# A change to a kernel

A Trainium2 kernel in raw Bass. Each change is traced through the code before it is run; then its result is given, and at the end why.

## The inputs

From the reference program:

~~~python
kernel_name = 'mk_xattn_ffn_d2_seqx_r8_c143a3'
~~~

The reference program's inputs, by name, type and shape:

~~~text
x: float32 [2, 256, 128]
ctx_1024: float32 [2, 512, 128]
mask_BxS2_bf1: bool [2, 512]
L0_xattn_Wq: float32 [128, 128]
L0_xattn_Wk: float32 [128, 128]
L0_xattn_Wv: float32 [128, 128]
L0_xattn_Wo: float32 [128, 128]
L0_xattn_bo: float32 [128]
L0_ffn_W_router: float32 [128, 8]
L0_ffn_b_router: float32 [8]
L0_ffn_W1: float32 [8, 128, 512]
L0_ffn_b1: float32 [8, 512]
L0_ffn_W2: float32 [8, 512, 128]
L0_ffn_b2: float32 [8, 128]
L1_xattn_cos: float32 [512, 32]
L1_xattn_sin: float32 [512, 32]
L1_xattn_ln_lat_g: float32 [128]
L1_xattn_ln_lat_b: float32 [128]
L1_xattn_ln_ctx_g: float32 [128]
L1_xattn_ln_ctx_b: float32 [128]
L1_xattn_Wq: float32 [128, 1024]
L1_xattn_Wkv: float32 [128, 2048]
L1_xattn_Wo: float32 [1024, 128]
L1_xattn_bo: float32 [128]
L1_ffn_weight: float32 [128, 128]
L1_ffn_bias: float32 [128]
~~~

## The kernel

This version passes the check below. Parts that the changes do not touch are left out, as marked.

~~~python
import math
from contextlib import ExitStack
import numpy as np
import concourse.bass as bass
from concourse import mybir
P = 128
B, S, S2, D = 2, 256, 512, 128
T, C = B * S, B * S2
TT, CT = T // P, C // P
QT, KT = S // P, S2 // P
H = 16
DK0 = D // H
DK1 = 64
HALF = DK1 // 2
PAIRS = H // 2
G = H // 4
E, FF, FT = 8, 4 * D, 4
NPART = 3
ROWS = NPART * NPART * DK0
MASK_ROW = ROWS
MAX_ROW = 96
NEG = 1.0e10
EPS = 1e-5
CLIP = 11.0
RING = 8
RING1 = 6
EARLY = 1
UNITS = B * H
ONE_ONE = float(np.uint32(0x3F803F80).view(np.float32))
MAGIC = 1.5 * 2.0 ** 23
def build(nc, a, out):
    f32, f32r, bf16, u8 = mybir.dt.float32, mybir.dt.float32r, mybir.dt.bfloat16, mybir.dt.uint8
    ALU, ACT, AX = mybir.AluOpType, mybir.ActivationFunctionType, mybir.AxisListType
    ctx = ExitStack()
    with ctx:
        def sb(name, shape, dt=f32):
            return ctx.enter_context(nc.sbuf_tensor(name, shape, dt))
        def over(name, shape, dt, offset):
            return nc.alloc_sbuf_tensor_at(name, shape, dt, offset=offset)
        def next_at():
            return (nc.sbuf_base + 31) // 32 * 32
        def sem(name):
            return ctx.enter_context(nc.semaphore(name))
        k_scr = nc.dram_tensor("k_scr", (B, NPART, P, S2), bf16, kind="Internal").ap()
        q_scr = nc.dram_tensor("q_scr", (B, NPART, P, S), bf16, kind="Internal").ap()
        m_scr = nc.dram_tensor("m_scr", (NPART, C), bf16, kind="Internal").ap()
        reg_k_at = next_at()
        reg_k = sb("reg_k", [P, 8192])
        Ks = reg_k[:, :].bitcast(bf16).rearrange("p (b h t) -> p b h t", b=B, h=H)
        kst0 = over("kst0", [P, H, S2], f32r, reg_k_at)
        reg_q = sb("reg_q", [P, 4096])
        Qs = reg_q[:, :].bitcast(bf16).rearrange("p (b h t) -> p b h t", b=B, h=H)
        rk1 = reg_q[:, :].rearrange("p (g h t) -> p g h t", g=G, h=2)
        wo1 = reg_q[:, 0:PAIRS * D].rearrange("p (a d) -> p a d", a=PAIRS)
        reg_p = sb("reg_p", [P, RING * 1024])
        prob = reg_p[:, :].rearrange("p (r n) -> p r n", r=RING)
        rot = reg_p[:, :].rearrange("p (r h w n) -> p r h w n", r=G, h=2, w=2)
        kround = reg_p[:, 6144:8192].rearrange("p (r n) -> p r n", r=4)
        qz = reg_p[:, 0:512].rearrange("p (t d) -> p t d", t=TT)
        qzb = reg_p[:, 512:768].bitcast(bf16).rearrange("p (t d) -> p t d", t=TT)
        qzT = reg_p[:, 768:1024].bitcast(bf16)
        reg_z = sb("reg_z", [P, 4096])
        kf = reg_z[:, 0:1024]
        qf = reg_z[:, 1024:1536]
        res = reg_z[:, 1536:2048]
# ... lines 66 to 78 left out
        wv1 = reg_p[:, 7168:8192]
        kst1 = [over(f"kst1_{i}", [P, H // 2, S2], f32r, at) for i, at in enumerate((w1_at, w2_at))]
        v1 = sb("v1", [P, CT, H * DK1])
        v0 = sb("v0", [P, CT, H, DK0 + 1])
        ctx_tok = sb("ctx_tok", [P, CT, D])
        wq1 = ctx_tok[:, :, :].rearrange("p c d -> p (c d)")
        ctxT = sb("ctxT", [P, C])
        x = sb("x", [P, TT, D])
        xb = sb("xb", [P, TT, D])
        y = sb("y", [P, TT, D])
        yT = sb("yT", [P, T])
        l0w = sb("l0w", [P, 4, D])
        wk1_at = next_at()
        wk1 = sb("wk1", [P, 2 * G, P])
        sums = ctxT[:, :].rearrange("p (r q) -> p r q", r=4)
        half_sums = v0[:, :, :, :].rearrange("p c h d -> p (c h d)")[:, 0:2 * S].rearrange("p (k q) -> p k q", k=2)
        reg_r_at = next_at()
        reg_r = sb("reg_r", [P, 2 * S2])
        cosT, sinT = reg_r[:, 0:S2], reg_r[:, S2:2 * S2]
        qq = [over(f"qq{i}", [P, 2, 2 * S], f32r, at) for i, at in enumerate((wk1_at, reg_r_at))]
        maskb = sb("maskb", [P, C], u8)
        mask16 = sb("mask16", [16, C // 16], u8)
# ... lines 101 to 115 left out
        scr1 = sb("scr1", [P, 1])
        st = sb("st", [P, CT + TT, 6])
        mv = sb("mv", [P, CT + TT, 2])
        ve = sb("ve", [P, CT + TT])
        rstd = sb("rstd", [P, CT + TT])
        shift = sb("shift", [P, CT])
        nmax = sb("nmax", [P, 2 * B, QT * H // 2])
        maxres = sb("maxres", [H, P])
# ... lines 124 to 127 left out
        wT = rs1[0:E, :, :].rearrange("p r q -> p (r q)")
        oT0 = yT
        gt = sb("gt", [P, QT, E, E])
        eq = sb("eq", [P, QT, E, E])
# ... lines 132 to 138 left out
        st2 = [ctx.enter_context(nc.psum_tensor(f"st{i}", [P, 1024], f32)) for i in range(2)]
        b4, b5, b6, b7 = (ctx.enter_context(nc.psum_tensor(f"b{i}", [P, 512], f32)) for i in (4, 5, 6, 7))
        bank = [st2[0][:, 0:512], st2[0][:, 512:1024], st2[1][:, 0:512], st2[1][:, 512:1024],
                b4[:, :], b5[:, :], b6[:, :], b7[:, :]]
        in_x, in_w0, in_ctxT, in_mask, in_ctx, in_cols, in_wv, in_rope, in_wk, in_small, in_w1, in_w2, \
            in_wq, in_wo, in_wf = (sem("in_" + n) for n in (
                "x", "w0", "ctxT", "mask", "ctx", "cols", "wv", "rope", "wk", "small", "w1", "w2", "wq", "wo", "wf"))
        consts = sem("consts")
        pool_step = sem("pool_step")
        stats = sem("stats")
        pow_done = sem("pow_done")
        dve_step = sem("dve_step")
        normed = sem("normed")
        tr = sem("tr")
        k0_ps, q0_ps, v0_ps = sem("k0_ps"), sem("q0_ps"), sem("v0_ps")
        q0_f, v0_sb = sem("q0_f"), sem("v0_sb")
        parts = sem("parts")
        mparts = sem("mparts")
        scr_k, scr_q = sem("scr_k"), sem("scr_q")
        scr_m = sem("scr_m")
        stack = [sem(f"stack{b}") for b in range(B)]
        ctx_shift, ctx_normed = sem("ctx_shift"), sem("ctx_normed")
        ctxn = sem("ctxn")
        v1_ps, v1_sb = sem("v1_ps"), sem("v1_sb")
        mx_ps, mx_done = sem("mx_ps"), sem("mx_done")
        misc_ps, misc_done = sem("misc_ps"), sem("misc_done")
        mt_parts = sem("mt_parts")
        max_rows = [sem(f"max_rows{q}") for q in range(2 * B)]
        st_ps, st_exp = sem("st_ps"), sem("st_exp")
        clipped, summed = sem("clipped"), sem("summed")
        pv0, o0_sb = sem("pv0"), sem("o0_sb")
        yT_sb = sem("yT_sb")
        rt_lg, rt_ex, rt_w, x_b2 = sem("rt_lg"), sem("rt_ex"), sem("rt_w"), sem("x_b2")
        h_ps, h_sb, y_ps, y_acc = sem("h_ps"), sem("h_sb"), sem("y_ps"), sem("y_acc")
        rot_m, rkey_sb = sem("rot_m"), sem("rkey_sb")
        kh_sb, kl_sb = sem("kh_sb"), sem("kl_sb")
        kst_out = [[sem(f"kst{b}_out{i}") for i in range(2)] for b in range(B)]
        xbias, x_new = sem("xbias"), sem("x_new")
        q1_ps, qh_sb, ql_sb = sem("q1_ps"), sem("qh_sb"), sem("ql_sb")
        pv1, o1_sb = sem("pv1"), sem("o1_sb")
        sc_ps, sc_sb = sem("sc_ps"), sem("sc_sb")
        qz_sb, qz_ps, qzT_sb, f_ps, fin = (sem(n) for n in ("qz_sb", "qz_ps", "qzT_sb", "f_ps", "fin"))
        stored = sem("stored")
        block = ctx.enter_context(nc.Block())
        order = []
        maxima = [("mx", q, i) for q in range(2 * B) for i in range(H)]
        def next_maxima(n):
            for _ in range(min(n, len(maxima))):
                order.append(maxima.pop(0))
                if order[-1][2] == 1 and order[-1][1]:
                    order.append(("mt", order[-1][1] - 1))
            if order[-1][0] == "st" and ("mt", 2 * B - 1) not in order:
                order.append(("mt", 2 * B - 1))
        for n in range(EARLY, 2 * CT):
            next_maxima(2)
            order.append(("v1", n))
        tail = [[("t1", b * QT), ("t1", b * QT + 1), ("t2", b), ("wo", b), ("yt", b), ("rt", b), ("wt", b), ("b2", b)]
                for b in range(B)]
        left = list(tail[0])
        for u in range(UNITS):
            order.append(("st", u))
            next_maxima(1)
            if u > 4 and u % 4:
                order.append(("pv", u // 4 - 1, u % 4 - 1))
            next_maxima(1)
            if u > 4 and u % 4 == 3:
                order.append(("pv", u // 4 - 1, 3))
            if u >= H + 3 and left:
                order.append(left.pop(0))
        order += [("pv", 2 * G - 1, k) for k in range(KT)]
        order += left
        order.append(("hid", 0))
        left = list(tail[1])
        kp_at = {1: 0, 3: 1, 5: 2, 7: 3, 9: 4, 10: 5, 12: 6, 13: 7}
        for n in range(B * E):
            if n + 1 < B * E:
                order.append(("hid", n + 1))
            if n in kp_at:
                order.append(("kp", kp_at[n]))
            order.append(("yy", n))
            if kp_at.get(n - 1, G) < G:
                order.append(("ks", kp_at[n - 1]))
            if n < E:
                order.append(left.pop(0))
            if E - 1 <= n < E + 2:
                order.append(("ln1", 0, n - E + 1))
            if n == E + 2:
                order.append(("l1t", 0))
            if n >= B * E - 2:
                order.append(("q1", n - B * E + 2))
        for n in range(UNITS // 2):
            for e in range(2):
                order.append(("s1", 2 * n + e))
                if n == 0 and e == 0:
                    order.append(("ln1", 1, 0))
# ... lines 234 to 253 left out
        def key_parts(i):
            if i < G:
                return rot[:, i, :, 1, :], rot[:, i, :, 0, :]
            i -= G
            return kround[:, 2 * (i % 2):2 * (i % 2) + 2, :], rk1[:, i // 2 * 2:i // 2 * 2 + 2, i % 2, :]
        def stacked(b, h):
            return kst0[:, h, :] if b == 0 else kst1[h // (H // 2)][:, h % (H // 2), :]
        def stacked_half(b, g, j, part, half):
            r = part * DK1 + half * HALF
            if b == 0:
                return kst0[r:r + HALF, 4 * g + j:4 * g + j + 5:4, :].bitcast(f32)
            return kst1[g // 2][r:r + HALF, j:j + 5:4, :].bitcast(f32)
        @block.sync
        def _(sp):
            def load(dst, src, s):
                sp.dma_start(dst, src).then_inc(s, 16)
            load(x[:, :, :], a["x"].rearrange("t p d -> p t d"), in_x)
            load(ctxT[:, :], a["ctxT"], in_ctxT)
            load(l0w[:, :, :], a["l0w"].rearrange("n p d -> p n d"), in_w0)
            load(mask16[:, :], a["mask"].rearrange("a (p n) -> (a p) n", p=16), in_mask)
            load(maskb[:, :], a["mask"].broadcast_to([P, C]), in_mask)
            load(ctx_tok[:, :, :], a["ctx"].rearrange("t p d -> p t d"), in_ctx)
            load(wv1, a["wv1"], in_wv)
            for dst, name in ((bias0, "bias0"), (bias1, "bias1"), (bias2, "bias2"), (brow, "brow")):
# ... lines 278 to 282 left out
            for b in range(B):
                kp = kparts if b == 0 else kparts1
                qp = qparts if b == 0 else qparts1
                def stack_keys(i):
                    r = i * NPART * DK0
                    sp.dma_start(Ks[r:r + NPART * DK0, b, :, :],
                                 k_scr[b].rearrange("j (d h) t -> (j d) h t", h=H)).then_inc(stack[b], 16)
                def stack_queries(i):
                    for j in range(NPART):
                        r = (i * NPART + j) * DK0
                        sp.dma_start(Qs[r:r + DK0, b, :, :],
                                     q_scr[b, i].rearrange("(d h) t -> d h t", h=H)).then_inc(stack[b], 16)
# ... lines 295 to 314 left out
                sp.dma_start(Ks[MASK_ROW:MASK_ROW + NPART, b, :, :],
                             m_scr[:, None, b * S2:(b + 1) * S2].broadcast_to([NPART, H, S2])).then_inc(stack[b], 16)
            for q in range(4):
                load(cosT[32 * q:32 * q + 32, :], a["cosT"], in_rope)
# ... lines 319 to 346 left out
                    for j in range(4):
                        sp.dma_start(stacked_half(1, i // 2 * 2, j, part, i % 2),
                                     key_parts(G + i)[part][HALF * j:HALF * (j + 1), :, :]).then_inc(kst_out[1][i % 2], 16)
            for i in range(2):
                sp.wait_ge(kst_out[1][i], 16 * 8)
            sp.dma_start(wo1, a["wo1"].rearrange("(a p) d -> p a d", p=P)).then_inc(in_wo, 16)
            sp.wait_ge(fin, 1)
            sp.dma_start(out.rearrange("t p d -> p t d"), qz[:, :, :]).then_inc(stored, 16)
            sp.wait_ge(stored, 16)
        @block.gpsimd
        def _(pool):
            steps = [0]
            def link(ins):
                steps[0] += 1
                ins.then_inc(pool_step, 1)
                pool.wait_ge(pool_step, steps[0])
            nc.gpsimd.memset(mhalf[:, :], -0.5)
            nc.gpsimd.memset(ones[:, :], 1.0)
            nc.gpsimd.memset(onesb[:, :], 1.0)
            nc.gpsimd.memset(tri[:, :, :], 1.0)
            link(nc.gpsimd.memset(ident[:, :], 0.0))
            link(nc.gpsimd.affine_select(out=ident[:, :], in_=ident[:, :], compare_op=ALU.not_equal, fill=1.0,
                                         base=0, pattern=[[-1, P]], channel_multiplier=1))
            link(nc.gpsimd.tensor_copy(identb[:, :], ident[:, :]))
            nc.gpsimd.affine_select(out=tri[:, :, :], in_=tri[:, :, :], compare_op=ALU.is_ge, fill=0.0,
                                    base=-1, pattern=[[1, E], [-1, E]], channel_multiplier=0).then_inc(consts, 1)
            pool.wait_ge(consts, 1)
            powers = [0]
            def power(tiles, first=CT):
                powers[0] += 1
                pool.wait_ge(stats, powers[0])
                nc.gpsimd.tensor_tensor(rstd[:, first:first + tiles], ve[:, first:first + tiles],
                                        mhalf[:, :].broadcast_to([P, tiles]), ALU.pow).then_inc(pow_done, 1)
            link(nc.gpsimd.memset(reg_q[64:128, 0:2048], ONE_ONE))
            power(TT)
            pool.wait_ge(pow_done, 1)
            nc.gpsimd.memset(reg_k[64:128, 0:4096], 0.0).then_inc(consts, 1)
            pool.wait_ge(consts, 2)
            pool.wait_ge(in_mask, 32)
            link(nc.gpsimd.tensor_scalar(mval[:, 0, :], mask16[:, :], NEG, NEG, ALU.mult, ALU.subtract))
            link(nc.gpsimd.tensor_copy(mpart[:, 0, :], mval[:, 0, :]))
            link(nc.gpsimd.tensor_tensor(mval[:, 1, :], mval[:, 0, :], mpart[:, 0, :], ALU.subtract))
            link(nc.gpsimd.tensor_copy(mpart[:, 1, :], mval[:, 1, :]))
            nc.gpsimd.tensor_tensor(mpart[:, 2, :], mval[:, 1, :], mpart[:, 1, :], ALU.subtract).then_inc(mparts, 1)
            pool.wait_ge(mparts, 1)
            power(CT, 0)
            pool.wait_ge(pow_done, 2)
            link(nc.gpsimd.memset(v0[:, :, :, DK0:DK0 + 1], 1.0))
            link(nc.gpsimd.memset(reg_q[64:128, 2048:4096], ONE_ONE))
            nc.gpsimd.memset(reg_k[64:128, 4096:8192], 0.0).then_inc(consts, 1)
            pool.wait_ge(consts, 3)
            pool.wait_ge(in_small, 16 * 8)
            nc.gpsimd.tensor_tensor(xb[:, :, :], x[:, :, :], bias0[:, None, :].broadcast_to([P, TT, D]),
                                    ALU.add).then_inc(xbias, 1)
            for item in order:
                kind = item[0]
                if kind == "wo":
                    power(QT)
                elif kind == "ln1":
                    _, b, i = item
                    if i < 2:
                        power(QT)
                    if i != 1:
                        continue
                    pool.wait_ge(x_new, B + b + 1)
                    nc.gpsimd.tensor_tensor(xb[:, b * QT:(b + 1) * QT, :], x[:, b * QT:(b + 1) * QT, :],
                                            bias1[:, None, :].broadcast_to([P, QT, D]), ALU.add).then_inc(xbias, 1)
                elif kind == "kp":
                    n = item[1]
                    pool.wait_ge(rot_m, n + 1)
                    for half, op in ((0, ALU.subtract), (1, ALU.add)):
                        src = rot[:, n % G, half, :, :]
                        dst = src[:, 0, :] if n < G else rk1[:, n - G, half, :]
                        nc.gpsimd.tensor_tensor(dst, src[:, 0, :], src[:, 1, :], op).then_inc(rkey_sb, 1)
                elif kind == "s1":
                    u = item[1]
                    pool.wait_ge(clipped, u + 1)
                    if u:
                        pool.wait_ge(summed, u)
                    p4 = prob[:, u % RING1, :].rearrange("p (k q) -> p k q", k=KT)
                    link(nc.gpsimd.tensor_tensor(half_sums, p4[:, 0:2, :], p4[:, 2:4, :], ALU.add))
                    if u >= 4:
                        pool.wait_ge(pv1, (u - 4) // 2 + 1)
                    nc.gpsimd.tensor_tensor(sums[:, u % 4, :], half_sums[:, 0, :], half_sums[:, 1, :],
                                            ALU.add).then_inc(summed, 1)
                elif kind == "w1o":
                    b = item[1]
                    power(QT)
                    pool.wait_ge(x_new, 2 * B + b + 1)
                    nc.gpsimd.tensor_tensor(xb[:, b * QT:(b + 1) * QT, :], x[:, b * QT:(b + 1) * QT, :],
                                            bias2[:, None, :].broadcast_to([P, QT, D]), ALU.add).then_inc(xbias, 1)
        @block.scalar
        def _(act):
            def load(dst, src, s):
                act.dma_start(dst, src).then_inc(s, 16)
            load(lncol[:, :], a["lncol"], in_cols)
            def values(n):
                act.wait_ge(v1_ps, n + 1)
                nc.scalar.activation(v1[:, n // 2, 512 * (n % 2):512 * (n % 2) + 512], bank[n % 4],
                                     ACT.Copy).then_inc(v1_sb, 1)
            act.wait_ge(q0_ps, 1)
            nc.scalar.activation(qf, bank[6], ACT.Copy, scale=1.0 / math.sqrt(DK0)).then_inc(q0_f, 1)
            for i in range(2):
                act.wait_ge(v0_ps, i + 1)
                nc.scalar.activation(v0[:, 4 * i:4 * i + 4, :, 0:DK0],
                                     bank[2 + i].rearrange("p (c h d) -> p c h d", c=4, h=H),
                                     ACT.Copy).then_inc(v0_sb, 1)
            act.wait_ge(ctx_shift, 1)
            for c in range(CT):
                last = nc.scalar.activation(ctx_tok[:, c, :], ctx_tok[:, c, :], ACT.Identity, scale=rstd[:, c:c + 1],
                                            bias=shift[:, c:c + 1])
            last.then_inc(ctx_normed, 1)
            act.wait_ge(in_cols, 16)
            for i in range(2):
                act.wait_ge(tr, 2 + i)
                nc.scalar.activation(ctxT[:, 512 * i:512 * i + 512], bank[i], ACT.Identity,
                                     scale=lncol[:, 2:3], bias=lncol[:, 3:4]).then_inc(ctxn, 1)
            for n in range(EARLY):
                values(n)
            for item in order:
# ... lines 467 to 488 left out
                elif kind == "l1t":
                    b = item[1]
                    act.wait_ge(misc_ps, misc[item])
                    nc.scalar.activation(yT[:, b * S:(b + 1) * S], bank[7][:, 0:S], ACT.Identity,
                                         scale=lncol[:, 0:1], bias=lncol[:, 1:2]).then_inc(misc_done, 1)
                elif kind == "ks":
# ... lines 495 to 514 left out
                    nc.scalar.activation(prob[:, u % RING1, :], st2[u % 2][:, :], ACT.Exp,
                                         scale=DK1 ** -0.5).then_inc(st_exp, 1)
        @block.vector
        def _(dve):
            steps = [0]
            def link(ins):
                steps[0] += 1
                ins.then_inc(dve_step, 1)
                dve.wait_ge(dve_step, steps[0])
            norms = [0]
            def norm_stats(src, first, tiles, at=CT):
                for t in range(tiles):
                    last = nc.vector.bn_stats(st[:, at + t, :], src[:, first + t, :])
                link(last)
                for t in range(tiles):
                    last = nc.vector.bn_aggr(mv[:, at + t, :], st[:, at + t, :])
                link(last)
                nc.vector.tensor_scalar_add(ve[:, at:at + tiles], mv[:, at:at + tiles, 1], EPS).then_inc(stats, 1)
                norms[0] += 1
            def norm_apply(dst, src, first, tiles):
                dve.wait_ge(pow_done, norms[0])
                for t in range(tiles):
                    last = nc.vector.tensor_scalar(dst[:, first + t, :], src[:, first + t, :], mv[:, CT + t, 0:1],
                                                   rstd[:, CT + t:CT + t + 1], ALU.subtract, ALU.mult)
                last.then_inc(normed, 1)
            def layer_norm(dst, src, first, tiles):
                norm_stats(src, first, tiles)
                norm_apply(dst, src, first, tiles)
            def split(dst, src, tmp):
                link(nc.vector.tensor_copy(dst[0], src))
                link(nc.vector.tensor_tensor(tmp, src, dst[0], ALU.subtract))
                link(nc.vector.tensor_copy(dst[1], tmp))
                return nc.vector.tensor_tensor(dst[2], tmp, dst[1], ALU.subtract)
            def take(item):
                dve.wait_ge(misc_ps, misc[item])
            dve.wait_ge(in_x, 16)
            norm_stats(x, 0, TT)
            norm_apply(y, x, 0, TT)
            dve.wait_ge(in_mask, 32)
            for b in range(B):
                kp = kparts if b == 0 else kparts1
                qp = qparts if b == 0 else qparts1
                dve.wait_ge(k0_ps, b + 1)
                link(nc.vector.tensor_tensor(kf[:, b * S2:(b + 1) * S2], bank[4 + b],
                                             maskb[:, b * S2:(b + 1) * S2], ALU.mult))
                if b == 0:
                    dve.wait_ge(tr, 1)
                    nc.vector.tensor_copy(yT[:, :], bank[7]).then_inc(yT_sb, 1)
                split([kp[:, j, :] for j in range(NPART)], kf[:, b * S2:(b + 1) * S2], res).then_inc(parts, 1)
                if b == 0:
                    dve.wait_ge(q0_f, 1)
                dve.wait_ge(parts, 2 * b + 1)
                split([qp[:, j, :] for j in range(NPART)], qf[:, b * S:(b + 1) * S], res2).then_inc(parts, 1)
                dve.wait_ge(parts, 2 * b + 2)
                if b == 0:
                    dve.wait_ge(in_ctx, 16)
                    norm_stats(ctx_tok, 0, CT, at=0)
                    dve.wait_ge(pow_done, 2)
                    nc.vector.scalar_tensor_tensor(out=shift[:, :], in0=mv[:, 0:CT, 0], scalar=-1.0, in1=rstd[:, 0:CT],
                                                   op0=ALU.mult, op1=ALU.mult).then_inc(ctx_shift, 1)
            nc.vector.memset(bank[6], 0.0).then_inc(o0_sb, 1)
            mx = 0
            for item in order:
                kind = item[0]
                if kind == "mx":
                    _, q, i = item
                    mx += 1
                    dve.wait_ge(mx_ps, mx)
                    nc.vector.tensor_reduce(nmax[:, q, i:i + 1], bank[4 + mx % 2], AX.X, ALU.max,
                                            negate=True).then_inc(mx_done, 1)
                elif kind == "mt":
                    q = item[1]
                    take(item)
                    src = bank[7][0:H, 0:P]
                    dst = maxpart[:, q, :, :]
                    link(nc.vector.tensor_copy(dst[:, 0, :], src))
                    nc.vector.tensor_tensor(maxres[:, :], src, dst[:, 0, :], ALU.subtract).then_inc(misc_done, 1)
                    dve.wait_ge(misc_done, misc[item])
                    link(nc.vector.tensor_copy(dst[:, 1, :], maxres[:, :]))
                    nc.vector.tensor_tensor(dst[:, 2, :], maxres[:, :], dst[:, 1, :], ALU.subtract).then_inc(mt_parts, 1)
                elif kind == "pv" and item[2] == KT - 1:
                    g = item[1]
                    dve.wait_ge(pv0, g + 1)
                    if g == 0:
                        dve.wait_ge(stack[1], 16 * 14)
                    nc.vector.tensor_copy(o0[:, g, :], bank[6][:, 0:S]).then_inc(o0_sb, 1)
                elif kind == "t1":
                    t = item[1]
                    take(item)
                    o = bank[7].rearrange("p (h c) -> p h c", h=H)
                    link(nc.vector.reciprocal(rs0[:, t, :], o[:, :, DK0]))
                    nc.vector.tensor_tensor(on0[:, t, :, :], o[:, :, 0:DK0],
                                            rs0[:, t, :, None].broadcast_to([P, H, DK0]), ALU.mult).then_inc(misc_done, 1)
                elif kind == "t2":
                    b = item[1]
                    take(item)
                    nc.vector.tensor_copy(oT0[:, b * S:(b + 1) * S], bank[7][:, 0:S]).then_inc(misc_done, 1)
                elif kind in ("wo", "w1o"):
# ... lines 613 to 633 left out
                elif kind == "yt":
                    b = item[1]
                    take(item)
                    nc.vector.tensor_copy(yT[:, b * S:(b + 1) * S], bank[7][:, 0:S]).then_inc(misc_done, 1)
                elif kind == "rt":
                    b = item[1]
# ... lines 640 to 653 left out
                    link(nc.vector.tensor_tensor(eq[:, :, :, :], eq[:, :, :, :],
                                                 tri[:, None, :, :].broadcast_to([P, QT, E, E]), ALU.mult))
                    link(nc.vector.tensor_tensor(gt[:, :, :, :], gt[:, :, :, :], eq[:, :, :, :], ALU.add))
                    link(nc.vector.tensor_reduce(rank[:, r, :], gt[:, :, :, :], AX.X, ALU.add))
                    dve.wait_ge(rt_ex, b + 1)
                    link(nc.vector.scalar_tensor_tensor(out=wgt[:, r, :], in0=rank[:, r, :], scalar=2.0, in1=ex[:, r, :],
                                                        op0=ALU.is_lt, op1=ALU.mult))
                    link(nc.vector.tensor_reduce(top[:, r], wgt[:, r, :], AX.X, ALU.add))
                    link(nc.vector.reciprocal(top[:, r], top[:, r]))
                    nc.vector.tensor_tensor(wgt[:, r, :], wgt[:, r, :], top[:, r, None].broadcast_to([P, QT, E]),
                                            ALU.mult).then_inc(rt_w, 1)
                elif kind == "wt":
                    b = item[1]
# ... lines 667 to 674 left out
                elif kind == "yy":
# ... lines 676 to 680 left out
                    for t in range(QT):
                        last = nc.vector.scalar_tensor_tensor(
                            out=x[:, b * QT + t, :], in0=bank[4 + n % 2][:, t * D:(t + 1) * D],
                            scalar=wgt[:, b * QT + t, e:e + 1], in1=x[:, b * QT + t, :], op0=ALU.mult, op1=ALU.add)
                    last.then_inc(y_acc, 1)
                    if e == E - 1:
                        dve.wait_ge(y_acc, n + 1)
                        nc.vector.tensor_copy(scr1[:, 0:1], x[:, b * QT, 0:1]).then_inc(x_new, 1)
                elif kind == "kp":
# ... lines 690 to 695 left out
                    take(item)
                    nc.vector.tensor_tensor(r[:, 0, 1, :], bank[7], sinT, ALU.mult)
                    nc.vector.tensor_tensor(r[:, 1, 0, :], bank[7], cosT, ALU.mult).then_inc(misc_done, 1)
                    nc.vector.tensor_tensor(r[:, 0, 0, :], bank[6], cosT, ALU.mult)
                    nc.vector.tensor_tensor(r[:, 1, 1, :], bank[6], sinT, ALU.mult).then_inc(rot_m, 1)
                elif kind == "ks":
                    i = item[1]
# ... lines 703 to 710 left out
                elif kind == "ln1":
# ... lines 712 to 716 left out
                    if i < 2:
                        norm_stats(y if i else x, b * QT, QT)
                elif kind == "s1":
                    u = item[1]
# ... lines 721 to 723 left out
                elif kind == "o1":
# ... lines 725 to 727 left out
                    nc.vector.tensor_tensor(oT1[:, n // PAIRS, n % PAIRS, :],
                                            bank[4 + n % 2][:, 0:S], rs1[:, n % 2, :], ALU.mult).then_inc(o1_sb, 1)
                    if n == 3:
                        nc.vector.tensor_reduce(sc[:, 1:2], wf[:, :], AX.X, ALU.add,
                                                apply_absolute_value=True).then_inc(sc_sb, 1)
            nc.vector.tensor_scalar_mul(sc[:, 4:5], sc[:, 2:3], 0.5)
            link(nc.vector.tensor_scalar_mul(sc[:, 5:6], sc[:, 2:3], -0.5))
            link(nc.vector.tensor_scalar(qw[:, 1, :], wf[:, :], sc[:, 5:6], None, ALU.is_lt))
            link(nc.vector.scalar_tensor_tensor(out=qw[:, 0, :], in0=wf[:, :], scalar=sc[:, 4:5], in1=qw[:, 1, :],
                                                op0=ALU.is_gt, op1=ALU.subtract))
            dve.wait_ge(sc_ps, 1)
            link(nc.vector.tensor_reduce(sc[:, 1:2], bank[7][:, 0:2 * P], AX.X, ALU.max))
            link(nc.vector.tensor_scalar_mul(sc[:, 5:6], sc[:, 1:2], 1.0 / 127.0))
            link(nc.vector.reciprocal(sc[:, 6:7], sc[:, 5:6]))
            link(nc.vector.tensor_scalar(qz[:, :, :], y[:, :, :], sc[:, 6:7], MAGIC, ALU.mult, ALU.add))
            nc.vector.tensor_scalar(qzb[:, :, :], qz[:, :, :], MAGIC, -128.0, ALU.subtract, ALU.max).then_inc(qz_sb, 1)
            link(nc.vector.tensor_tensor(sc[:, 7:8], sc[:, 5:6], sc[:, 2:3], ALU.mult))
            dve.wait_ge(qz_ps, 1)
            nc.vector.tensor_scalar(qzT[:, :], bank[4].bitcast(bf16)[:, 0:T], 127.0, None, ALU.min).then_inc(qzT_sb, 1)
            dve.wait_ge(xbias, 1 + 2 * B)
            dve.wait_ge(f_ps, 1)
            nc.vector.scalar_tensor_tensor(out=qz[:, :, :], in0=bank[6].rearrange("p (t d) -> p t d", t=TT),
                                           scalar=sc[:, 7:8], in1=xb[:, :, :], op0=ALU.mult, op1=ALU.add).then_inc(fin, 1)
        @block.tensor
        def _(pe):
            def mm(o, l, r, start=True, stop=True):
                return nc.tensor.matmul(o, l, r, start=start, stop=stop)
            def transposes(src, first, tiles, dst):
                for t in range(tiles):
                    last = nc.tensor.transpose(dst[:, t * P:(t + 1) * P], src[:, first + t, :], ident[:, :])
                return last
            def values(n):
                if n >= 4:
                    pe.wait_ge(v1_sb, n - 3)
                mm(bank[n % 4], ctxT[:, (n // 2) * P:(n // 2 + 1) * P],
                   wv1[:, 512 * (n % 2):512 * (n % 2) + 512]).then_inc(v1_ps, 1)
            def free(item):
                if misc[item] > 1:
                    pe.wait_ge(misc_done, misc[item] - 1)
            pe.wait_ge(in_w0, 16)
            pe.wait_ge(in_ctxT, 16)
            for b in range(B):
                mm(bank[4 + b], l0w[:, 1, :], ctxT[:, b * S2:(b + 1) * S2]).then_inc(k0_ps, 1)
            pe.wait_ge(consts, 1)
            pe.wait_ge(normed, 1)
            transposes(y, 0, TT, bank[7]).then_inc(tr, 1)
            for i in range(2):
                for c in range(4):
                    ct = 4 * i + c
                    last = mm(bank[2 + i][:, c * D:(c + 1) * D], ctxT[:, ct * P:(ct + 1) * P], l0w[:, 2, :])
                last.then_inc(v0_ps, 1)
                if i == 0:
                    pe.wait_ge(yT_sb, 1)
                    mm(bank[6], l0w[:, 0, :], yT[:, :]).then_inc(q0_ps, 1)
            pe.wait_ge(ctx_normed, 1)
            for i in range(2):
                transposes(ctx_tok, 4 * i, 4, bank[i]).then_inc(tr, 1)
            pe.wait_ge(in_wv, 16)
            pe.wait_ge(v0_sb, 2)
            pe.wait_ge(ctxn, 2)
            for n in range(EARLY):
                values(n)
            mx = 0
            for item in order:
                kind = item[0]
                if item in misc:
                    free(item)
                if kind == "v1":
                    values(item[1])
                elif kind == "mx":
                    _, q, i = item
                    b, h, t = q // 2, 8 * (q % 2) + i // 2, i % 2
                    if q % 2 == 0 and i == 0:
                        if b == 0:
                            pe.wait_ge(parts, 3)
                        pe.wait_ge(stack[b], 16 * 14)
                    mx += 1
                    if mx > 2:
                        pe.wait_ge(mx_done, mx - 2)
                    mm(bank[4 + mx % 2], Qs[0:MAX_ROW, b, h, t * P:(t + 1) * P], Ks[0:MAX_ROW, b, h, :]).then_inc(mx_ps, 1)
                elif kind == "mt":
                    q = item[1]
                    pe.wait_ge(mx_done, (q + 1) * H)
                    nc.tensor.transpose(bank[7][0:H, 0:P], nmax[:, q, :],
                                        ident[:, :]).then_inc(misc_ps, 1)
                elif kind == "st":
                    u = item[1]
                    b, h = u // H, u % H
                    if u % 8 == 0:
                        pe.wait_ge(max_rows[u // 8], 16 * NPART)
                    if u == 0:
                        pe.wait_ge(v1_sb, 2 * CT)
                    if u >= 2:
                        pe.wait_ge(st_exp, u - 1)
                    for k in range(KT):
                        last = mm(st2[u % 2][:, k * S:(k + 1) * S], Ks[:, b, h, k * P:(k + 1) * P], Qs[:, b, h, :])
                    last.then_inc(st_ps, 1)
                elif kind == "pv":
# ... lines 826 to 830 left out
                    for j in range(4):
                        u = 4 * g + j
                        last = mm(bank[6][32 * j:32 * j + DK0 + 1, 0:S], v0[:, b * KT + k, u % H, :],
                                  prob[:, u % RING, k * S:(k + 1) * S], start=(k == 0), stop=(k == KT - 1))
                    if k == KT - 1:
# ... lines 836 to 850 left out
                elif kind == "wo":
                    b = item[1]
                    for t in range(QT):
                        last = mm(bank[7][:, t * D:(t + 1) * D], oT0[:, (b * QT + t) * P:(b * QT + t + 1) * P], l0w[:, 3, :])
                    last.then_inc(misc_ps, 1)
                elif kind in ("yt", "l1t"):
# ... lines 857 to 859 left out
                elif kind == "rt":
                    b = item[1]
                    pe.wait_ge(in_small, 16 * 8)
                    for t in range(QT):
                        last = mm(bank[7][:, t * E:(t + 1) * E], yT[:, (b * QT + t) * P:(b * QT + t + 1) * P], wr[:, :])
                    last.then_inc(misc_ps, 1)
                elif kind == "wt":
# ... lines 867 to 871 left out
                elif kind == "b2":
                    b = item[1]
                    for t in range(QT):
                        last = mm(bank[7][:, t * D:(t + 1) * D], wT[:, (b * QT + t) * P:(b * QT + t + 1) * P], b2[:, :])
                    last.then_inc(misc_ps, 1)
                elif kind == "hid":
# ... lines 878 to 884 left out
                    for f in range(FT):
                        if n >= 1:
                            pe.wait_ge(h_sb, (n - 1) * FT + f + 1)
                        mm(bank[f][:, 0:S], w1[:, e, f * P:(f + 1) * P], yT[:, b * S:(b + 1) * S]).then_inc(h_ps, 1)
                elif kind == "yy":
                    n = item[1]
# ... lines 891 to 897 left out
                    for t in range(QT):
                        for f in range(FT):
                            last = mm(bank[4 + n % 2][:, t * D:(t + 1) * D], hT[:, n % 2, f, t * P:(t + 1) * P],
                                      w2[:, e, f, :], start=(f == 0), stop=(f == FT - 1))
                    last.then_inc(y_ps, 1)
                elif kind == "kp":
# ... lines 904 to 910 left out
                    for part in range(2):
                        last = mm(bank[6 + part], wk1[:, 2 * g + part, :], ctxT[:, b * S2:(b + 1) * S2])
                    last.then_inc(misc_ps, 1)
                elif kind == "q1":
# ... lines 915 to 923 left out
                    for e in range(2):
                        for twice in range(2):
                            w = (2 * p + e) * DK1
                            last = mm(bank[6][twice * DK1:(twice + 1) * DK1, e * S:(e + 1) * S], wq1[:, w:w + DK1],
                                      yT[:, b * S:(b + 1) * S])
                    last.then_inc(q1_ps, 1)
                elif kind == "s1":
# ... lines 931 to 941 left out
                    for k in range(KT):
                        for part in range(2):
                            last = mm(st2[u % 2][:, k * S:(k + 1) * S], stacked(b, h)[:, k * P:(k + 1) * P],
                                      qq[u // 2 % 2][:, part, (h % 2) * S:(h % 2 + 1) * S], start=(part == 0), stop=(part == 1))
                    last.then_inc(st_ps, 1)
                elif kind == "o1":
# ... lines 948 to 955 left out
                    for k in range(KT):
                        for e in range(2):
                            h = 2 * p + e
                            mm(dst[64 * e:64 * e + 64, 0:S], v1[:, b * KT + k, h * DK1:(h + 1) * DK1],
                               prob[:, (2 * n + e) % RING1, k * S:(k + 1) * S], start=(k == 0), stop=(k == KT - 1))
                    pe.wait_ge(summed, 2 * n + 2)
                    for e in range(2):
                        last = mm(dst[64 * e:64 * e + 64, S:2 * S], ones[:, 0:64], sums[:, (2 * n + e) % 4, :])
                    last.then_inc(pv1, 1)
                elif kind == "w1p":
# ... lines 966 to 968 left out
                    for t in range(QT):
                        for p in range(item[1], item[2]):
                            mm(bank[7 - t][:, 0:D], oT1[:, 1, p, t * P:(t + 1) * P], wo1[:, p, :],
                               start=(p == 0), stop=False)
                elif kind == "w1o":
                    b = item[1]
                    if b == 0:
                        pe.wait_ge(in_wo, 16)
                        pe.wait_ge(sc_sb, 1)
                        mm(bank[7][:, S:S + 1], ones[:, :], sc[:, 1:2])
                    pe.wait_ge(o1_sb, PAIRS * (b + 1))
                    for t in range(QT):
                        if b == 1:
                            p = PAIRS - 1
                            last = mm(bank[7 - t][:, 0:D], oT1[:, b, p, t * P:(t + 1) * P], wo1[:, p, :], start=False)
                            continue
                        for p in range(PAIRS):
                            last = mm(bank[7][:, t * D:(t + 1) * D], oT1[:, b, p, t * P:(t + 1) * P], wo1[:, p, :],
                                      start=(p == 0), stop=(p == PAIRS - 1))
                    last.then_inc(misc_ps, 1)
            pe.wait_ge(misc_done, len(misc))
            for b in range(B):
                pe.wait_ge(sc_sb, 2 + b)
                last = mm(bank[7][:, b * P:(b + 1) * P], sc[:, 3 * b:3 * b + 1].broadcast_to([P, P]), ident[:, :])
            last.then_inc(sc_ps, 1)
            pe.wait_ge(qz_sb, 1)
# ... lines 995 to 998 left out
            for t in range(TT):
                last = mm(bank[6][:, t * D:(t + 1) * D], qzT[:, t * P:(t + 1) * P], qw[:, 0, :])
            last.then_inc(f_ps, 1)
def kernel(**inputs):
# ... lines 1003 to 1008 left out
    arrays = {
        "x": v["x"].reshape(TT, P, D),
        "ctx": v["ctx_1024"].reshape(CT, P, D),
        "ctxT": v["ctx_1024"].reshape(C, D).T,
        "mask": v["mask_BxS2_bf1"].reshape(1, C).view(np.uint8),
        "l0w": np.stack([v["L0_xattn_Wq"].T[:, dh], v["L0_xattn_Wk"].T[:, dh], v["L0_xattn_Wv"].T, v["L0_xattn_Wo"].T]),
        "bias0": v["L0_xattn_bo"].reshape(1, D),
        "bias1": v["L1_xattn_bo"].reshape(1, D),
# ... lines 1017 to 1026 left out
    aps = {n: nc.dram_tensor("in_" + n, a.shape, mybir.dt.from_np(a.dtype), kind="ExternalInput").ap()
           for n, a in arrays.items()}
    out = nc.dram_tensor("out_0", (TT, P, D), mybir.dt.float32, kind="ExternalOutput").ap()
# ... lines 1030 to 1033 left out
~~~

## The check

Each version is built for the chip and then run in the instruction-level simulator with its race detector on. The run must end, and the outputs must be finite and agree with the reference within bounds. A version can fail by a data race, a semaphore race, a deadlock, NaN or inf, wrong values, a read of memory that it has not written, or a refusal by the build. The simulator fills memory that was never written with NaN and refuses most reads of bytes that still belong to an earlier tile. The race detector takes semaphore waits and drains, with what follows from them, as order. Queue order serves between TensorE's matmuls and transposes, except in the row-tile case below; on another engine it does not order a compute instruction's write after an earlier compute instruction's read, whatever the distance. It also counts as data races, when nothing orders them, two engines on one PSUM bank and 32-partition quadrant, reads included; two matmuls from different row tiles of one tiling mode into one bank and quadrant; and two Pool instructions in which different Q7 cores both read or both write the same 16 partitions, the cores being counted from each operand's start partition. A wait on an engine's compute instruction covers its earlier compute instructions. Most reads of SBUF or PSUM bytes last written under another tensor's name are refused, padding included.

## Change 1, to the kernel above

~~~diff
--- before.py
+++ after.py
@@ -24,7 +24,7 @@
 CLIP = 11.0
 RING = 8
 RING1 = 6
-EARLY = 1
+EARLY = 8
 UNITS = B * H
 ONE_ONE = float(np.uint32(0x3F803F80).view(np.float32))
 MAGIC = 1.5 * 2.0 ** 23
@@ -382,6 +382,8 @@
             pool.wait_ge(pow_done, 1)
             nc.gpsimd.memset(reg_k[64:128, 0:4096], 0.0).then_inc(consts, 1)
             pool.wait_ge(consts, 2)
+            power(CT, 0)
+            pool.wait_ge(pow_done, 2)
             pool.wait_ge(in_mask, 32)
             link(nc.gpsimd.tensor_scalar(mval[:, 0, :], mask16[:, :], NEG, NEG, ALU.mult, ALU.subtract))
             link(nc.gpsimd.tensor_copy(mpart[:, 0, :], mval[:, 0, :]))
@@ -389,8 +391,6 @@
             link(nc.gpsimd.tensor_copy(mpart[:, 1, :], mval[:, 1, :]))
             nc.gpsimd.tensor_tensor(mpart[:, 2, :], mval[:, 1, :], mpart[:, 1, :], ALU.subtract).then_inc(mparts, 1)
             pool.wait_ge(mparts, 1)
-            power(CT, 0)
-            pool.wait_ge(pow_done, 2)
             link(nc.gpsimd.memset(v0[:, :, :, DK0:DK0 + 1], 1.0))
             link(nc.gpsimd.memset(reg_q[64:128, 2048:4096], ONE_ONE))
             nc.gpsimd.memset(reg_k[64:128, 4096:8192], 0.0).then_inc(consts, 1)
@@ -550,6 +550,8 @@
             dve.wait_ge(in_x, 16)
             norm_stats(x, 0, TT)
             norm_apply(y, x, 0, TT)
+            dve.wait_ge(in_ctx, 16)
+            norm_stats(ctx_tok, 0, CT, at=0)
             dve.wait_ge(in_mask, 32)
             for b in range(B):
                 kp = kparts if b == 0 else kparts1
@@ -562,16 +564,13 @@
                     nc.vector.tensor_copy(yT[:, :], bank[7]).then_inc(yT_sb, 1)
                 split([kp[:, j, :] for j in range(NPART)], kf[:, b * S2:(b + 1) * S2], res).then_inc(parts, 1)
                 if b == 0:
+                    dve.wait_ge(pow_done, 2)
+                    nc.vector.scalar_tensor_tensor(out=shift[:, :], in0=mv[:, 0:CT, 0], scalar=-1.0, in1=rstd[:, 0:CT],
+                                                   op0=ALU.mult, op1=ALU.mult).then_inc(ctx_shift, 1)
                     dve.wait_ge(q0_f, 1)
                 dve.wait_ge(parts, 2 * b + 1)
                 split([qp[:, j, :] for j in range(NPART)], qf[:, b * S:(b + 1) * S], res2).then_inc(parts, 1)
                 dve.wait_ge(parts, 2 * b + 2)
-                if b == 0:
-                    dve.wait_ge(in_ctx, 16)
-                    norm_stats(ctx_tok, 0, CT, at=0)
-                    dve.wait_ge(pow_done, 2)
-                    nc.vector.scalar_tensor_tensor(out=shift[:, :], in0=mv[:, 0:CT, 0], scalar=-1.0, in1=rstd[:, 0:CT],
-                                                   op0=ALU.mult, op1=ALU.mult).then_inc(ctx_shift, 1)
             nc.vector.memset(bank[6], 0.0).then_inc(o0_sb, 1)
             mx = 0
             for item in order:
@@ -766,19 +765,18 @@
                     pe.wait_ge(misc_done, misc[item] - 1)
             pe.wait_ge(in_w0, 16)
             pe.wait_ge(in_ctxT, 16)
-            for b in range(B):
-                mm(bank[4 + b], l0w[:, 1, :], ctxT[:, b * S2:(b + 1) * S2]).then_inc(k0_ps, 1)
+            mm(bank[4], l0w[:, 1, :], ctxT[:, 0:S2]).then_inc(k0_ps, 1)
             pe.wait_ge(consts, 1)
             pe.wait_ge(normed, 1)
             transposes(y, 0, TT, bank[7]).then_inc(tr, 1)
+            mm(bank[5], l0w[:, 1, :], ctxT[:, S2:2 * S2]).then_inc(k0_ps, 1)
+            pe.wait_ge(yT_sb, 1)
+            mm(bank[6], l0w[:, 0, :], yT[:, :]).then_inc(q0_ps, 1)
             for i in range(2):
                 for c in range(4):
                     ct = 4 * i + c
                     last = mm(bank[2 + i][:, c * D:(c + 1) * D], ctxT[:, ct * P:(ct + 1) * P], l0w[:, 2, :])
                 last.then_inc(v0_ps, 1)
-                if i == 0:
-                    pe.wait_ge(yT_sb, 1)
-                    mm(bank[6], l0w[:, 0, :], yT[:, :]).then_inc(q0_ps, 1)
             pe.wait_ge(ctx_normed, 1)
             for i in range(2):
                 transposes(ctx_tok, 4 * i, 4, bank[i]).then_inc(tr, 1)
~~~

### Trace

**Step 1. The hunks.**
- `EARLY = 1` to `EARLY = 8`. This touches the `order` builder, `for n in range(EARLY)` on PE and ACT, and banks 0-3, `v1`, `v1_ps`, `v1_sb`.
- Pool: `power(CT, 0)` and `pool.wait_ge(pow_done, 2)` move ahead of the mask splitting. This touches `ve`, `rstd`, `stats`, `pow_done`.
- DVE: `in_ctx` wait and `norm_stats(ctx_tok, 0, CT, at=0)` move ahead of the `in_mask` wait.
- DVE: the `pow_done` wait and the write of `shift` move between the key split and the `q0_f` wait.
- PE: the k0 product for b=1 (bank 5) goes after the transposes of `y` (bank 7). The q0 product (bank 6) goes ahead of the v0 products (banks 2, 3).

**Step 2. Early values on PE and ACT.** PE runs `values(0)` to `values(7)` after `in_wv`, `v0_sb >= 2` and `ctxn >= 2`.
- Trips 0-3 write banks 0-3. Banks 0 and 1 were last read by ACT under `ctxn`, banks 2 and 3 under `v0_sb`.
- Trip 4 waits `v1_sb >= 1` and rewrites bank 0. Trip 7 waits `v1_sb >= 4` and rewrites bank 3.
- ACT's trips wait `v1_ps >= 1` to `>= 8` and each raises `v1_sb`, so it drains as PE fills.

Trip n needs only ACT's trip n-4, so there is no cycle here.

**Step 3. `order` with EARLY = 8.** `for n in range(EARLY, 2 * CT)` is `range(8, 16)`, which is eight trips. Each calls `next_maxima(2)`, so 16 maxima are placed.
- `maxima` lists q=0 with i=0..15 first (`range(H)`, H = 16), then q=1, and so on.
- Trip n=8 places (0,0) and (0,1). For (0,1) the test `order[-1][2] == 1 and order[-1][1]` gives q = 0, which is false, so no `mt` is placed.
- Trip n=12 places (0,8) and (0,9), with no `mt`.
- Trip n=15 places (0,14) and (0,15), then `("v1", 15)`.

The second `if` in `next_maxima` asks for `order[-1][0] == "st"`. No `st` exists yet, so it is false throughout this phase. After the loop the maxima of q=0 are complete but `("mt", 0)` is absent.

**Step 4. The unit loop.**
- u=0: `order.append(("st", 0))`. `next_maxima(1)` places (1,0), with i = 0 and so no `mt`. The next call places (1,1). Now i == 1 and q = 1, so `("mt", 0)` is appended.

The sequence is therefore ..., mx(0,15), v1 15, st 0, mx(1,0), mx(1,1), mt 0, st 1.

Does the `"st"` branch add anything in trip 0? After (1,0) the last item is `mx`, so no.

For comparison, EARLY = 1 gives 15 trips and 30 maxima: sixteen of q=0 and (1,0) to (1,13). There (1,1) falls in the ninth trip (n=9) and brings `mt 0` ahead of `st 0`.

**Step 5. What `st 0` waits for on PE.** The `st` code reads `if u % 8 == 0: pe.wait_ge(max_rows[u // 8], 16 * NPART)`. For u=0 that is `max_rows[0] >= 48`.

What can raise `max_rows[0]`? No increment of it is printed; it lies in left-out lines. The count 16 * NPART fits three DMAs, one for each part of the maxima. Those parts are `maxpart[:, 0, :, :]`, which DVE writes in its `mt` branch, ending in `.then_inc(mt_parts, 1)`. DVE begins that branch with `take(item)`, a wait on `misc_ps`. The increment of `misc_ps` for `mt 0` comes from PE: `nc.tensor.transpose(bank[7][0:H, 0:P], nmax[:, q, :], ...).then_inc(misc_ps, 1)`.

PE issues that transpose in its `mt 0` item, three items after `st 0`. PE's stream is one program, and a wait on it holds everything behind. The chain is: PE at `st 0` waits for `max_rows[0]`, which needs DVE's `maxpart`, which needs `misc_ps`, which needs PE's later `mt 0`. That closes a cycle.

**Step 6. Can another path break the cycle?** Lines 234-253 may number `misc` or extend `order`, but they follow the printed appends, and the kernel's only visible source of row maxima is `mt`. A sync engine that raised `max_rows[0]` without `mt_parts` would copy unwritten `maxpart`, which the passing version has no cause to do. The left-out lines are not read further.

**Step 7. Later groups.** Do groups 1-3 have the same fault? (2,1) is maximum number 34. With 16 before the loop and two per unit, number 34 falls in u=8, after `st 8` is appended. `st 8` waits `max_rows[1]` and `mt 1` follows it, so the same inversion recurs.

**Step 8. Moved statistics.** DVE's second `stats` increment now comes from `norm_stats(ctx_tok, ...)` before k0, and Pool's second `power` waits `stats >= 2`. `norm_apply(y, ...)` waited `pow_done >= 1` with `norms` at 1, before the count grew. The `ctx_tok` slots 0-7 of `st`, `mv` and `ve` are apart from slots 8-11 of `x`. `shift` follows `pow_done >= 2`, and ACT's rewrite of `ctx_tok` follows `ctx_shift`. The order holds.

**Step 9. Moved PE products.** Bank 5 is written once before DVE's `k0_ps >= 2`. The q0 product waits `yT_sb`, raised by DVE after `k0_ps >= 1` and `tr >= 1`, both earlier on PE. PE now raises `q0_ps`, ACT's first wait, ahead of the v0 products. DVE's `pow_done >= 2` depends on Pool, which at that point depends only on DVE's earlier `stats`. No cycle and no shared bank arise here. The first maximum uses bank 5 after `parts >= 3`, which covers the read of `kf` for b=1.

**Step 10. Weighing.** The prologue moves all close. The fault that remains is the position of `mt 0` behind `st 0`, fixed by the arithmetic of `order` and independent of timing. Nothing before `st 0` looks racy, so the forecast is a run that stops with PE waiting on `max_rows[0]`. The one uncertainty is the left-out increment of that semaphore.

Verdict before the run: it deadlocks (chance of passing: 3 in 100).

### Result

The version deadlocked.

~~~text
DeadlockException: Deadlock detected!
simulate(): machine quiescent with 37 timeline(s) still parked — deadlock:
  core 0 I-1138: parked on SemWait { wait: SyncWait { sync_type: semaphore, id: 139, ant_name: Some("mx_ps"), wait_mode: sem_ge_imm, wait_value: Some(17), wait_reg: None }, receive_overhead_ns: 7 }
  core 0 I-127: parked on SemWait { wait: SyncWait { sync_type: semaphore, id: 143, ant_name: Some("mt_parts"), wait_mode: sem_ge_imm, wait_value: Some(1), wait_reg: None }, receive_overhead_ns: 0 }
  core 0 I-1880: parked on SemWait { wait: SyncWait { sync_type: semaphore, id: 144, ant_name: Some("max_rows0"), wait_mode: sem_ge_imm, wait_value: Some(48), wait_reg: None }, receive_overhead_ns: 12 }
[cut]
~~~

## Trying a fix

Steps 4 and 5 found it, and step 7 its repeats. `max_rows0` below 48 is `st 0`'s wait, `mt_parts` below 1 is the unmade `mt 0`, and `mx_ps` below 17 is the maximum (1,0) behind `st 0`. Restoring 30 maxima before the units cures all groups.

~~~diff
--- before.py
+++ after.py
@@ -191,5 +191,5 @@
                 order.append(("mt", 2 * B - 1))
         for n in range(EARLY, 2 * CT):
-            next_maxima(2)
+            next_maxima(4 if n > EARLY else 2)
             order.append(("v1", n))
         tail = [[("t1", b * QT), ("t1", b * QT + 1), ("t2", b), ("wo", b), ("yt", b), ("rt", b), ("wt", b), ("b2", b)]
~~~

Eight trips now place 2 + 7 * 4 = 30 maxima. Number 18, (1,1), falls in trip n=12 and brings `mt 0` before `st 0`; the unit loop then matches the passing version, so `mt 1` follows (2,1) in u=1. EARLY stays 8. The remaining risk is a left-out line tied to the early values or to the moved prologue. The failed run reached the seventeenth maximum without a reported race, which makes that risk small. Chance of passing: 92 in 100.

The patched version passed the check.

The run confirms that 30 maxima before the units end the deadlock and that the check finds no fault behind it; the patched version was not run on a chip. The patch cures the order and keeps every hunk of the change. It gives up the interleaving of 14 maxima with units. A call `next_maxima(2)` after the values loop would also put each `mt` ahead of its `st` by count, though no run tested it.

## Why change 1 failed

The deciding rule comes from the code: each engine runs one program, so a wait cannot be met by work that stands behind it. Before the change the longer values loop protected `st 0`, by count alone. A chip would hang too (not run); the Trainium skill's page on debugging hangs names unsatisfiable semaphore waits as a cause.

The trace in hindsight. The forecast was right. Steps 3 to 5 decided it, and they hold. Steps 5 and 6 inferred the left-out increments of `max_rows`; the parked waits support that chain, and the wait for the 17th maximum confirms the count of 16. Step 7 asked about groups 1 to 3 but worked only group 1. Recounted, the 50th maximum falls in unit 16 behind `st 16`, and `mt 3` is appended behind `st 24`, so all four groups are inverted. The patched version passed, which bears out step 10 that the prologue moves were not at fault.

To carry over. When a constant shortens a phase that interleaves two kinds of work in one engine's program, recount where each producer item lands and check that it stands before the item on that engine that waits, through other engines, for its result.
